# A change to a kernel

A Trainium2 kernel in Tile for eight cores. Each change is traced through the code before it is run; then its result is given, and at the end why.

## The kernel

This version passes the check below. Lines that stand in the diff are not repeated here, as marked.

~~~python
import math
import ml_dtypes
import numpy as np
import concourse.bass as bass
import concourse.tile as tile
from concourse import mybir
BF = mybir.dt.bfloat16
F32 = mybir.dt.float32
I16 = mybir.dt.int16
ACT = mybir.ActivationFunctionType
ALU = mybir.AluOpType
AX = mybir.AxisListType
P = 128
D = 512
DC = 4
E = 8
TWO_PI = 2.0 * math.pi
def input_shard_spec():
    return {"L0_attn_x": (("core_a", "core_b"), None, None)}
def _tables():
    ident = np.eye(P, dtype=np.float32)
    tri = np.triu(np.ones((P, P), np.float32))
    ones = np.ones((P, P), np.float32)
    msk = np.zeros((P, 2, 8, 4), np.float32)
    for half in range(2):
        for k in range(4):
            for h in range(8):
                msk[half * 64 + k * 8 + h, :, h, k] = 1.0
    selc = np.zeros((P, 2, P), np.float32)
    for p in range(2):
        for m in range(32):
            selc[p * 64 + m, p, m] = 1.0
# ... lines 33 to 63 stand in the diff
    out = outs[0]
    I = {k[3:]: v[tuple(slice(None) for _ in v.shape)] for k, v in ins.items()}
    cb_np, thc_np, core_np = _tables()
    t_cb = nc.inline_tensor(cb_np, name="t_cb")
    t_id = nc.inline_tensor(np.eye(P, dtype=np.float32), name="t_id")
    t_thc = nc.inline_tensor(thc_np, name="t_thc")
    t_core = nc.inline_tensor(core_np, name="t_core")
    import contextlib
    with contextlib.ExitStack() as st:
        sb = st.enter_context(tc.sbuf_pool(name="sb", bufs=1))
        wk = st.enter_context(tc.sbuf_pool(name="wk", bufs=2))
        sm = st.enter_context(tc.sbuf_pool(name="sm", bufs=4))
        psA = st.enter_context(tc.psum_pool(name="psA", bufs=2))
        psO = st.enter_context(tc.psum_pool(name="psO", bufs=2))
        psG = st.enter_context(tc.psum_pool(name="psG", bufs=2))
        def psa(name="a"):
            return psA.tile([P, 512], F32, name=name, tag="a")
        def pso():
            return psO.tile([P, 512], F32, name="o", tag="o")
        def psg():
# ... lines 84 to 124 stand in the diff
            f0 = g * 192
            n = 0
            while n < 24:
                f = f0 + n * 8
# ... lines 129 to 151 stand in the diff
        call = [sb.tile([P, 8, 64], F32, name=f"call{b}") for b in range(2)]
        omsg = [sb.tile([P, D], BF, name=f"omsg{b}") for b in range(2)]
        oall = [sb.tile([P, 8, D], BF, name=f"oall{b}") for b in range(2)]
        shared = [t[:] for t in (*zall, *call, *oall)]
        cc = st.enter_context(tc.collective(replica_groups=[list(range(8))], shared_outs=shared, sems=6))
        def bcast(slot, dst, src):
# ... lines 158 to 238 stand in the diff
            mv = sm.tile([P, 2], F32, name="mv")
            nc.vector.bn_aggr(mv[:], stt[:])
            rstd = sm.tile([P, 1], F32, name="rstd")
# ... lines 242 to 259 stand in the diff
            nc.vector.tensor_scalar(sneg[:], m8[:, 0:1], m8[:, 1:2], -0.5, op0=ALU.add, op1=ALU.mult)
            th = sm.tile([P, E], F32, name="th")
            nc.scalar.activation(th[:], lg[:, 0:E], ACT.Tanh, bias=sneg[:])
            nc.vector.tensor_scalar(th[:], th[:], 0.5, 0.5, op0=ALU.mult, op1=ALU.add)
            gt = sm.tile([P, 9], BF, name="gt")
            nc.vector.memset(gt[:, 8:9], 1.0)
            nc.vector.scalar_tensor_tensor(gt[:, 0:E], lg[:, 0:E], m8[:, 1:2], th[:], op0=ALU.is_ge, op1=ALU.mult)
            gps = psg()
            for e in range(E):
                nc.tensor.matmul(
# ... lines 270 to 342 stand in the diff
            tps = psa()
            tpb = tps[:].bitcast(BF)
            for c in range(DC):
                nc.tensor.transpose(tpb[:, c * P : c * P + P], xn[:, c * P : c * P + P], ident)
            xT = wk.tile([P, DC, P], BF, name="xTa")
            nc.vector.tensor_copy(xT[:], tpb[:, 0:512].rearrange("p (c t) -> p c t", c=DC))
            zp = psa()
            for o in range(3):
                w = 128 if o < 2 else 32
                for c in range(DC):
                    nc.tensor.matmul(
# ... lines 354 to 389 stand in the diff
            lp = sm.tile([P, 32], F32, name="lp")
# ... lines 391 to 397 stand in the diff
                    nc.tensor.matmul(
                        up[:, s * 512 : s * 512 + 512], kv[b][s * 64 : s * 64 + 64, i, :], thx[s * 64 : s * 64 + 64, i, :],
# ... lines 400 to 465 stand in the diff
                            skip_group_check=True,
                        )
                for i, qq in enumerate((qa[b], qb[b])):
                    nc.tensor.matmul(
                        yp[:, 0:384], qq[:, g, :], cw[i][:, g].rearrange("p n k -> p (n k)"), start=False, stop=i == 1,
                        skip_group_check=True,
                    )
# ... lines 473 to 478 stand in the diff
            nc.vector.tensor_tensor(yv[:], ysb[:, :, 0:24, :], ysb[:, :, 24:48, :], op=ALU.mult)
            nc.vector.tensor_tensor(yv[:], yv[:], th[:], op=ALU.mult)
            yf = yv[:].rearrange("p g n k -> p (g n k)")
            tpp = psa()
            tpb = tpp[:].bitcast(BF)
# ... lines 484 to 511 stand in the diff
~~~

## The check

Each version is built for the chip and then run in the instruction-level simulator with its race detector on. The run must end, and the outputs must be finite and agree with the reference within bounds. A version can fail by a data race, a semaphore race, a deadlock, NaN or inf, wrong values, a read of memory that it has not written, or a refusal by the build. The simulator fills memory that was never written with NaN and refuses most reads of bytes that still belong to an earlier tile. Tile gives a tile its slot at its first write; tiles of one tag take their slots in the order in which the code first writes them, while other ready work may be reordered; a deadlock over slots is found when the kernel is built.

## Change 1, to the kernel above

~~~diff
--- before.py
+++ after.py
@@ -33,31 +33,32 @@
             selc[p * 64 + 32 + m, p, 64 + m] = 1.0
     sel_a = np.zeros((P, 2, 8, 8), np.float32)
     sel_b = np.zeros((P, 2, 8, 8), np.float32)
-    for h in range(8):
-        sel_a[h, :, h, :] = 1.0
-        sel_b[h, 0, h, :] = -1.0
-        sel_b[h, 1, h, :] = 1.0
+    k8m = np.zeros((P, 8), np.float32)
+    for p in range(P):
+        h = p % 8
+        sel_a[p, :, h, :] = 1.0
+        sel_b[p, 0, h, :] = -1.0
+        sel_b[p, 1, h, :] = 1.0
+        k8m[p, (p // 8) % 8] = 1.0
     cb = np.concatenate(
-        [ident, tri, ones, msk.reshape(P, 64), selc.reshape(P, 256), sel_a.reshape(P, 128), sel_b.reshape(P, 128)],
+        [
+            ident, tri, ones, msk.reshape(P, 64), selc.reshape(P, 256), sel_a.reshape(P, 128), sel_b.reshape(P, 128), k8m
+        ],
         axis=1,
     ).astype(ml_dtypes.bfloat16)
     thc = np.zeros((32, 2, 64, 4), np.float32)
     thc[0] = 192.0
     thc[1, 0] = 0.25
     thc = thc.reshape(32, 512).astype(ml_dtypes.bfloat16)
-    core = np.zeros((8, P, 28), np.float32)
+    core = np.zeros((8, P, 6), np.float32)
     for c in range(8):
         par = c % 2
-        if par == 1:
-            core[c, :, c - 1] = 1.0
-        core[c, :, 8 + (c - par)] = 1.0
-        core[c, :, 8 + (c - par) + 1] = 1.0
-        if par == 0:
-            core[c, :, 16 + c + 1] = 1.0
+        core[c, :, 0] = float(par)
+        core[c, :, 1] = 1.0 - par
         for b in range(2):
             pos = (2 * b + par) * P + np.arange(P)
-            core[c, :, 24 + 2 * b] = -np.maximum(511.0 - pos, 0.0)
-            core[c, :, 25 + 2 * b] = -pos
+            core[c, :, 2 + 2 * b] = -np.maximum(511.0 - pos, 0.0)
+            core[c, :, 3 + 2 * b] = -pos
     return cb, thc, core
 def kernel(tc, ins, outs):
     nc = tc.nc
@@ -84,41 +85,61 @@
             return psG.tile([P, 1024], F32, name="g", tag="g")
         pid = nc.sync.partition_id()
         par = nc.sync.snap(pid % 2)
+        pv = nc.vector.partition_id()
+        mate = nc.vector.snap(pv + 1 - (pv % 2) * 2)
+        slope = sb.tile([P, 32], BF, name="slope")
+        nc.scalar.dma_start(out=slope[:, 0:28], in_=I["attn_decay_slopes"].unsqueeze(0).to_broadcast([P, 28]))
+        nc.scalar.dma_start(out=slope[:, 28:32], in_=I["attn_anchor_slopes"].unsqueeze(0).to_broadcast([P, 4]))
+        idf = sb.tile([P, P], F32, name="idf")
+        nc.scalar.dma_start(out=idf[:], in_=t_id[:, :])
         x0 = [sb.tile([P, D], BF, name=f"x0_{b}") for b in range(2)]
         xd = I["attn_x"]
         for b in range(2):
             nc.sync.dma_start(out=x0[b][:], in_=xd[0, bass.ds(par * P + b * 2 * P, P), :])
+        sw1 = sb.tile([P, DC, 512], BF, name="sw1")
+        sw2 = sb.tile([P, DC, 512], BF, name="sw2")
+        nc.sync.dma_start(out=sw1[:], in_=I["ffn_shared_w1"].rearrange("(c p) h -> p c h", p=P))
         cb = sb.tile([P, cb_np.shape[1]], BF, name="cb")
-        nc.scalar.dma_start(out=cb[:], in_=t_cb[:, :])
-        idf = sb.tile([P, P], F32, name="idf")
-        nc.scalar.dma_start(out=idf[:], in_=t_id[:, :])
-        core = sb.tile([P, 28], F32, name="core")
+        nc.gpsimd.dma_start(out=cb[:], in_=t_cb[:, :])
+        brow = sb.tile([20, P], BF, name="brow")
+        nc.gpsimd.dma_start(out=brow[0:16, :], in_=I["ffn_b1"].rearrange("e (c p) -> (e c) p", p=P))
+        nc.gpsimd.dma_start(out=brow[16:20, :], in_=I["ffn_shared_b1"].rearrange("(c p) -> c p", p=P))
+        gw = sb.tile([P, DC, E], BF, name="gw")
+        nc.gpsimd.dma_start(out=gw[:], in_=I["ffn_gate_w"].rearrange("(c p) e -> p c e", p=P))
+        core = sb.tile([P, 6], F32, name="core")
         nc.sync.dma_start(out=core[:], in_=t_core[bass.ds(pid, 1), :, :].rearrange("o p k -> (o p) k"))
+        nc.sync.dma_start(out=sw2[:], in_=I["ffn_shared_w2"].rearrange("(c p) h -> p c h", p=P))
         ident, tri, ones = cb[:, 0:128], cb[:, 128:256], cb[:, 256:384]
         msk = cb[:, 384:448]
         selc = [cb[:, 448 + 128 * p : 576 + 128 * p] for p in range(2)]
-        sel_a, sel_b = cb[0:8, 704:832], cb[0:8, 832:960]
-        gw = sb.tile([P, DC, E], BF, name="gw")
-        nc.scalar.dma_start(out=gw[:], in_=I["ffn_gate_w"].rearrange("(c p) e -> p c e", p=P))
-        brow = sb.tile([20, P], BF, name="brow")
-        nc.scalar.dma_start(out=brow[0:16, :], in_=I["ffn_b1"].rearrange("e (c p) -> (e c) p", p=P))
-        nc.scalar.dma_start(out=brow[16:20, :], in_=I["ffn_shared_b1"].rearrange("(c p) -> c p", p=P))
-        sw1 = sb.tile([P, DC, 512], BF, name="sw1")
-        sw2 = sb.tile([P, DC, 512], BF, name="sw2")
-        nc.sync.dma_start(out=sw1[:], in_=I["ffn_shared_w1"].rearrange("(c p) h -> p c h", p=P))
-        nc.sync.dma_start(out=sw2[:], in_=I["ffn_shared_w2"].rearrange("(c p) h -> p c h", p=P))
+        sel_a, sel_b, k8m = cb[:, 704:832], cb[:, 832:960], cb[:, 960:968]
         w1 = [sb.tile([P, DC, 256], BF, name=f"w1_{e}") for e in range(E)]
         w2 = [sb.tile([P, 2, 512], BF, name=f"w2_{e}") for e in range(E)]
         for e in range(E):
             nc.sync.dma_start(out=w1[e][:], in_=I["ffn_w1"][e].rearrange("(c p) h -> p c h", p=P))
             nc.sync.dma_start(out=w2[e][:], in_=I["ffn_w2"][e].rearrange("(c p) h -> p c h", p=P))
         b2s = sb.tile([9, 512], BF, name="b2s")
-        nc.scalar.dma_start(out=b2s[0:8, :], in_=I["ffn_b2"][:, :])
-        nc.scalar.dma_start(out=b2s[8:9, :], in_=I["ffn_shared_b2"].unsqueeze(0))
+        nc.gpsimd.dma_start(out=b2s[0:8, :], in_=I["ffn_b2"][:, :])
+        nc.gpsimd.dma_start(out=b2s[8:9, :], in_=I["ffn_shared_b2"].unsqueeze(0))
         wmem = sb.tile([P, DC, 288], BF, name="wmem")
         nc.sync.dma_start(out=wmem[:], in_=I["attn_W_mem"].rearrange("(c p) h -> p c h", p=P))
-        wq = wk.tile([P, DC, 512], BF, name="wq", tag="pt", bufs=4)
+        wq = sb.tile([P, DC, 512], BF, name="wq")
         nc.sync.dma_start(out=wq[:], in_=I["attn_W_q"].rearrange("(c p) h -> p c h", p=P))
+        crow = sb.tile([4, 288], BF, name="crow")
+        nc.gpsimd.dma_start(out=crow[:], in_=I["attn_conv_k"].rearrange("j o c -> (j o) c"))
+        sscale = sb.tile([32, 1], BF, name="sscale")
+        nc.gpsimd.dma_start(out=sscale[:], in_=I["attn_score_scale"].unsqueeze(1))
+        thr = sb.tile([P, 4, 8], BF, name="thr")
+        nc.vector.memset(thr[:], 0.0)
+        thd = I["attn_theta"].rearrange("a b k h m -> (a b k h) m").rearrange("(i s r) m -> s r i m", s=2, r=32)
+        for s in range(2):
+            nc.sync.dma_start(out=thr[s * 64 : s * 64 + 32, :, :], in_=thd[s])
+        thx = sb.tile([P, 4, 512], BF, name="thx")
+        wri = sb.tile([P, 2, 2, 48], BF, name="wri")
+        for i, nm in enumerate(("attn_W_re", "attn_W_im")):
+            nc.sync.dma_start(out=wri[:, i], in_=I[nm].rearrange("k h n -> (k h) n").rearrange("(c p) n -> p c n", p=P))
+        nrow = sb.tile([2, P], BF, name="nrow")
+        nc.gpsimd.dma_start(out=nrow[:], in_=I["attn_norm_scale"].rearrange("a b k h -> (a b k h)").rearrange("(c p) -> c p", p=P))
         wo = sb.tile([P, 6, 512], BF, name="wo")
         wod = I["attn_W_out"].rearrange("(g k n) d -> g n k d", k=8, n=24)
         for g in range(4):
@@ -129,23 +150,6 @@
                 cnt = min(24 - n, (P - f % P) // 8)
                 nc.sync.dma_start(out=wo[f % P : f % P + cnt * 8, f // P, :], in_=wod[g, n : n + cnt])
                 n += cnt
-        crow = sb.tile([4, 288], BF, name="crow")
-        nc.gpsimd.dma_start(out=crow[:], in_=I["attn_conv_k"].rearrange("j o c -> (j o) c"))
-        sscale = sb.tile([32, 1], BF, name="sscale")
-        nc.gpsimd.dma_start(out=sscale[:], in_=I["attn_score_scale"].unsqueeze(1))
-        slope = sb.tile([P, 32], BF, name="slope")
-        nc.gpsimd.dma_start(out=slope[:, 0:28], in_=I["attn_decay_slopes"].unsqueeze(0).to_broadcast([P, 28]))
-        nc.gpsimd.dma_start(out=slope[:, 28:32], in_=I["attn_anchor_slopes"].unsqueeze(0).to_broadcast([P, 4]))
-        thr = sb.tile([P, 4, 8], BF, name="thr")
-        nc.vector.memset(thr[:], 0.0)
-        thd = I["attn_theta"].rearrange("a b k h m -> (a b k h) m").rearrange("(i s r) m -> s r i m", s=2, r=32)
-        for s in range(2):
-            nc.gpsimd.dma_start(out=thr[s * 64 : s * 64 + 32, :, :], in_=thd[s])
-        wr = [wk.tile([8, 32, 48], BF, name=f"wr{i}", tag="pt", bufs=4) for i in range(2)]
-        nc.gpsimd.dma_start(out=wr[0][:], in_=I["attn_W_re"].rearrange("k h n -> h k n"))
-        nc.gpsimd.dma_start(out=wr[1][:], in_=I["attn_W_im"].rearrange("k h n -> h k n"))
-        nrow = sb.tile([32, 8], BF, name="nrow")
-        nc.gpsimd.dma_start(out=nrow[:], in_=I["attn_norm_scale"].rearrange("a b k h -> (a b k) h"))
         zmsg = [sb.tile([P, 9], BF, name=f"zmsg{b}") for b in range(2)]
         zall = [sb.tile([P, 8, 9], BF, name=f"zall{b}") for b in range(2)]
         cmsg = [sb.tile([P, 64], F32, name=f"cmsg{b}") for b in range(2)]
@@ -158,81 +162,14 @@
             cc.remote_dma_broadcast_einops(dst[:], src[:], remote_sem=cc.sems[slot], repeat="R p f -> S p R f")
             cc.wait_inc(cc.sems[slot], 16, acquire=[dst[:]])
         nhalf = sb.tile([P, 1], F32, name="nhalf")
-        nc.gpsimd.memset(nhalf[:], -0.5)
+        nc.vector.memset(nhalf[:], -0.5)
         ebase = sb.tile([P, 32], F32, name="ebase")
-        nc.gpsimd.memset(ebase[:], math.e)
-        for t in zmsg:
-            nc.gpsimd.memset(t[:], 0.0)
-        tp = psa()
-        tpb = tp[:].bitcast(BF)
-        nc.tensor.transpose(tpb[:, 0:20], brow[:], ident[0:20, 0:20])
-        b1c = sb.tile([P, 20], F32, name="b1c")
-        nc.vector.tensor_copy(b1c[:], tpb[:, 0:20])
-        logw = sb.tile([P, 2, 32], F32, name="logw")
+        nc.vector.memset(ebase[:], math.e)
         sp_a = sb.tile([P, 32], F32, name="sp_a")
         sp_b = sb.tile([P, 32], F32, name="sp_b")
-        nc.scalar.activation(sp_a[:], slope[:], ACT.Abs)
-        nc.scalar.activation(sp_a[:], sp_a[:], ACT.Exp, scale=-1.0)
+        nc.vector.scalar_tensor_tensor(sp_a[:], slope[:], -1.0, slope[:], op0=ALU.mult, op1=ALU.min)
+        nc.scalar.activation(sp_a[:], sp_a[:], ACT.Exp)
         nc.scalar.activation(sp_a[:], sp_a[:], ACT.Ln, bias=1.0)
-        nc.vector.tensor_scalar(sp_b[:], slope[:], 0.0, None, op0=ALU.max)
-        nc.vector.tensor_tensor(sp_a[:], sp_a[:], sp_b[:], op=ALU.add)
-        for b in range(2):
-            nc.vector.tensor_scalar(logw[:, b, 0:28], sp_a[:, 0:28], core[:, 24 + 2 * b : 25 + 2 * b], None, op0=ALU.mult)
-            nc.vector.tensor_scalar(logw[:, b, 28:32], sp_a[:, 28:32], core[:, 25 + 2 * b : 26 + 2 * b], None, op0=ALU.mult)
-        def setup_attn():
-            tp = psa()
-            tpb = tp[:].bitcast(BF)
-            for c in range(2):
-                nc.tensor.transpose(tpb[:, c * 16 : c * 16 + 4], crow[:, c * P : c * P + P], ident[0:4, 0:4])
-            nc.tensor.transpose(tpb[0:32, 32:36], crow[:, 256:288], ident[0:4, 0:4])
-            nc.tensor.transpose(tpb[0:8, 48:80], nrow[:], ident[0:32, 0:32])
-            ck = sb.tile([P, 3, 4], F32, name="ck")
-            for c in range(2):
-                nc.vector.tensor_copy(ck[:, c, :], tpb[:, c * 16 : c * 16 + 4])
-            nc.vector.tensor_scalar(ck[0:32, 2, :], tpb[0:32, 32:36], sscale[:], None, op0=ALU.mult)
-            nrm = sb.tile([8, 32], F32, name="nrm")
-            nc.vector.tensor_copy(nrm[:], tpb[0:8, 48:80])
-            dg = sb.tile([P, 4, 4, P], BF, name="dg")
-            for i in range(4):
-                for j in range(4):
-                    nc.gpsimd.tensor_scalar(dg[:, i, j, :], selc[i % 2], ck[:, i // 2, j : j + 1], None, op0=ALU.mult)
-            dgs = sb.tile([32, 4, 32], BF, name="dgs")
-            for j in range(4):
-                nc.gpsimd.tensor_scalar(dgs[:, j, :], ident[0:32, 0:32], ck[0:32, 2, j : j + 1], None, op0=ALU.mult)
-            thx = sb.tile([P, 4, 512], BF, name="thx")
-            for i in range(4):
-                nc.gpsimd.tensor_tensor(
-                    thx[:, i, :].rearrange("p (a m k) -> p a m k", a=16, m=8),
-                    msk.rearrange("p (a k) -> p a k", a=16).unsqueeze(2).to_broadcast([P, 16, 8, 4]),
-                    thr[:, i, :].unsqueeze(1).unsqueeze(3).to_broadcast([P, 16, 8, 4]),
-                    op=ALU.mult,
-                )
-            for s in range(2):
-                nc.gpsimd.dma_start(
-                    out=thx[s * 64 + 32 : s * 64 + 64, :, :], in_=t_thc[:, :].unsqueeze(1).to_broadcast([32, 4, 512])
-                )
-            wab = []
-            for i, sel in ((0, sel_a), (1, sel_b)):
-                wn = sb.tile([8, 4, 48, 8], BF, name=f"wn{i}", tag="wn")
-                for g in range(4):
-                    nc.gpsimd.tensor_tensor(
-                        wn[:, g].rearrange("p n k -> p k n"),
-                        wr[i][:, g * 8 : g * 8 + 8, :],
-                        nrm[:, g * 8 : g * 8 + 8].unsqueeze(2).to_broadcast([8, 8, 48]),
-                        op=ALU.mult,
-                    )
-                wx = sb.tile([P, 4, 48, 8], BF, name=f"wx{i}")
-                for g in range(4):
-                    w_ps = psa()
-                    nc.tensor.matmul(w_ps[:, 0:384], sel, wn[:, g].rearrange("p n k -> p (n k)"), start=True, stop=True)
-                    nc.scalar.copy(wx[:, g].rearrange("p n k -> p (n k)"), w_ps[:, 0:384])
-                wab.append(wx)
-            wqa = sb.tile([P, DC, 4, 2, 64], BF, name="wqa")
-            for dc in range(DC):
-                nc.gpsimd.tensor_copy(
-                    wqa[:, dc].rearrange("p g c f -> p g f c"), wq[:, dc, :].rearrange("p (g f c) -> p g f c", g=4, c=2)
-                )
-            return dg, dgs, thx, wab, wqa
         def layernorm(src, dst):
             stt = sm.tile([P, 6], F32, name="stt")
             nc.vector.bn_stats(stt[:], src[:])
@@ -242,18 +179,25 @@
             nc.vector.tensor_scalar(rstd[:], mv[:, 1:2], 1e-5, None, op0=ALU.add)
             nc.gpsimd.tensor_tensor(rstd[:], rstd[:], nhalf[:], op=ALU.pow)
             nc.vector.tensor_scalar(dst[:], src[:], mv[:, 0:1], rstd[:], op0=ALU.subtract, op1=ALU.mult)
-        def ffn_pre(xin, xT, gT, gB, b):
+        def ffn_pre(xin):
             xn = wk.tile([P, D], F32, name="xn")
             layernorm(xin, xn)
             tps = psa()
             for c in range(DC):
                 nc.tensor.transpose(tps[:, c * P : c * P + P], xn[:, c * P : c * P + P], idf[:])
-            x32 = wk.tile([P, DC, P], F32, name="x32")
-            nc.scalar.copy(xT[:, :, b * P : b * P + P], tps[:].rearrange("p (c t) -> p c t", c=DC))
-            nc.vector.tensor_copy(x32[:], tps[:].rearrange("p (c t) -> p c t", c=DC))
+            xT = wk.tile([P, DC, P], BF, name="xT")
+            xl = wk.tile([P, DC, P], BF, name="xl")
+            tv = tps[:].rearrange("p (c t) -> p c t", c=DC)
+            nc.scalar.copy(xT[:], tv)
+            nc.vector.tensor_tensor(xl[:], tv, xT[:], op=ALU.subtract)
+            return xT, xl
+        def ffn_gate(xT, xl):
             lg = psa()
-            for c in range(DC):
-                nc.tensor.matmul(lg[:, 0:E], x32[:, c, :], gw32[:, c, :], start=c == 0, stop=c == DC - 1)
+            for j, xx in enumerate((xT, xl)):
+                for c in range(DC):
+                    nc.tensor.matmul(
+                        lg[:, 0:E], xx[:, c, :], gw[:, c, :], start=j == 0 and c == 0, stop=j == 1 and c == DC - 1
+                    )
             m8 = sm.tile([P, 8], F32, name="m8")
             nc.vector.max(m8[:], lg[:, 0:E])
             sneg = sm.tile([P, 1], F32, name="sneg")
@@ -270,73 +214,114 @@
                     gps[:, e * P : e * P + P], gt[:, e : e + 1].to_broadcast([P, P]), ident, start=e % 4 == 0, stop=e % 4 == 3,
                     skip_group_check=True,
                 )
-            nc.vector.tensor_copy(gB[:, :, b * P : b * P + P], gps[:].rearrange("p (e t) -> p e t", e=E))
+            gB = wk.tile([P, E, P], BF, name="gB")
+            nc.vector.tensor_copy(gB[:], gps[:].rearrange("p (e t) -> p e t", e=E))
             gtp = psa()
             nc.tensor.transpose(gtp[:].bitcast(BF)[0:9, 0:P], gt[:], ident)
-            nc.vector.tensor_copy(gT[:, b * P : b * P + P], gtp[:].bitcast(BF)[0:9, 0:P])
-        def ffn_main(xT, gT, gB, blocks):
-            lo, n = blocks[0] * P, len(blocks) * P
-            acc = {b: pso() for b in blocks}
-            first = {b: True for b in blocks}
+            gT = wk.tile([9, P], BF, name="gT")
+            nc.vector.tensor_copy(gT[:], gtp[:].bitcast(BF)[0:9, 0:P])
+            return gT, gB
+        def ffn_main(xT, gT, gB):
+            acc = pso()
+            first = True
             for u in range(2 + E):
-                hs = wk.tile([P, 2, 256], BF, name="hs")
+                hs = wk.tile([P, 2, P], BF, name="hs", bufs=4)
                 hp = psa()
                 for hc in range(2):
                     for c in range(DC):
                         lhs = sw1[:, c, (u * 2 + hc) * P : (u * 2 + hc + 1) * P] if u < 2 else w1[u - 2][:, c, hc * P : hc * P + P]
-                        nc.tensor.matmul(
-                            hp[:, hc * 256 : hc * 256 + n], lhs, xT[:, c, lo : lo + n], start=c == 0, stop=c == DC - 1,
-                        )
+                        nc.tensor.matmul(hp[:, hc * P : hc * P + P], lhs, xT[:, c, :], start=c == 0, stop=c == DC - 1)
                 for hc in range(2):
                     col = 16 + u * 2 + hc if u < 2 else (u - 2) * 2 + hc
-                    nc.scalar.activation(hs[:, hc, 0:n], hp[:, hc * 256 : hc * 256 + n], ACT.Gelu, bias=b1c[:, col : col + 1])
+                    nc.scalar.activation(hs[:, hc, :], hp[:, hc * P : hc * P + P], ACT.Gelu, bias=b1c[:, col : col + 1])
                 if u >= 2:
-                    hg = wk.tile([P, 2, 256], BF, name="hg")
+                    hg = wk.tile([P, 2, P], BF, name="hg", bufs=4)
                     nc.vector.tensor_tensor(
-                        hg[:, :, 0:n], hs[:, :, 0:n], gB[:, u - 2, lo : lo + n].unsqueeze(1).to_broadcast([P, 2, n]), op=ALU.mult
+                        hg[:], hs[:], gB[:, u - 2, :].unsqueeze(1).to_broadcast([P, 2, P]), op=ALU.mult
                     )
                 else:
                     hg = hs
-                for bi, b in enumerate(blocks):
-                    for hc in range(2):
-                        rhs = sw2[:, u * 2 + hc, :] if u < 2 else w2[u - 2][:, hc, :]
-                        nc.tensor.matmul(acc[b][:], hg[:, hc, bi * P : bi * P + P], rhs, start=first[b], stop=False)
-                        first[b] = False
-            for b in blocks:
-                nc.tensor.matmul(acc[b][:], gT[:, b * P : b * P + P], b2s[:], start=False, stop=True)
+                for hc in range(2):
+                    rhs = sw2[:, u * 2 + hc, :] if u < 2 else w2[u - 2][:, hc, :]
+                    nc.tensor.matmul(acc[:], hg[:, hc, :], rhs, start=first, stop=False)
+                    first = False
+            nc.tensor.matmul(acc[:], gT[:], b2s[:], start=False, stop=True)
             return acc
-        gw32 = sb.tile([P, DC, E], F32, name="gw32")
-        nc.vector.tensor_copy(gw32[:], gw[:])
-        xT1 = sb.tile([P, DC, 256], BF, name="xT1", tag="xT")
-        gT1 = sb.tile([9, 256], BF, name="gT1", tag="gT")
-        gB1 = sb.tile([P, E, 256], BF, name="gB1", tag="gB")
+        tp0 = psa()
+        tpb0 = tp0[:].bitcast(BF)
+        nc.tensor.transpose(tpb0[:, 0:20], brow[:], ident[0:20, 0:20])
+        b1c = sb.tile([P, 20], F32, name="b1c")
+        nc.vector.tensor_copy(b1c[:], tpb0[:, 0:20])
+        xs = [ffn_pre(x0[b]) for b in range(2)]
+        gs = [ffn_gate(*xs[b]) for b in range(2)]
+        x1 = [sb.tile([P, D], F32, name=f"x1_{b}") for b in range(2)]
+        def ffn1(b):
+            acc = ffn_main(xs[b][0], *gs[b])
+            nc.vector.scalar_tensor_tensor(x1[b][:], acc[:], 0.5, x0[b][:], op0=ALU.mult, op1=ALU.add)
+        ffn1(0)
+        logw = sb.tile([P, 2, 32], F32, name="logw")
+        nc.vector.tensor_scalar(sp_b[:], slope[:], 0.0, None, op0=ALU.max)
+        nc.vector.tensor_tensor(sp_a[:], sp_a[:], sp_b[:], op=ALU.add)
         for b in range(2):
-            ffn_pre(x0[b], xT1, gT1, gB1, b)
-        acc = ffn_main(xT1, gT1, gB1, [0, 1])
-        dg, dgs, thx, wab, wqa = setup_attn()
-        x1 = [sb.tile([P, D], F32, name=f"x1_{b}") for b in range(2)]
-        for b in range(2):
-            nc.vector.scalar_tensor_tensor(x1[b][:], acc[b][:], 0.5, x0[b][:], op0=ALU.mult, op1=ALU.add)
+            nc.vector.tensor_scalar(logw[:, b, 0:28], sp_a[:, 0:28], core[:, 2 + 2 * b : 3 + 2 * b], None, op0=ALU.mult)
+            nc.vector.tensor_scalar(logw[:, b, 28:32], sp_a[:, 28:32], core[:, 3 + 2 * b : 4 + 2 * b], None, op0=ALU.mult)
         kv = [sb.tile([P, 4, P], BF, name=f"kv{b}") for b in range(2)]
+        zT = [sb.tile([P, 3, 131], BF, name=f"zT{b}") for b in range(2)]
         for b in range(2):
             nc.gpsimd.memset(kv[b][:], 1.0)
-        zT = [sb.tile([P, 3, 131], BF, name=f"zT{b}") for b in range(2)]
-        nc.gpsimd.memset(zT[0][:], 0.0)
-        nc.gpsimd.memset(zT[1][:], 0.0)
+            nc.gpsimd.memset(zT[b][:], 0.0)
+            nc.gpsimd.memset(zmsg[b][:], 0.0)
+        tp = psa()
+        tpb = tp[:].bitcast(BF)
+        for c in range(2):
+            nc.tensor.transpose(tpb[:, c * 16 : c * 16 + 4], crow[:, c * P : c * P + P], ident[0:4, 0:4])
+        nc.tensor.transpose(tpb[0:32, 32:36], crow[:, 256:288], ident[0:4, 0:4])
+        nc.tensor.transpose(tpb[:, 48:50], nrow[:], ident[0:2, 0:2])
+        ck = sb.tile([P, 3, 4], F32, name="ck")
+        for c in range(2):
+            nc.vector.tensor_copy(ck[:, c, :], tpb[:, c * 16 : c * 16 + 4])
+        nc.vector.tensor_scalar(ck[0:32, 2, :], tpb[0:32, 32:36], sscale[:], None, op0=ALU.mult)
+        nrm = sb.tile([P, 2], F32, name="nrm")
+        nc.vector.tensor_copy(nrm[:], tpb[:, 48:50])
+        dg = sb.tile([P, 4, 4, P], BF, name="dg")
+        for i in range(4):
+            for j in range(4):
+                nc.vector.tensor_scalar(dg[:, i, j, :], selc[i % 2], ck[:, i // 2, j : j + 1], None, op0=ALU.mult)
+        dgs = sb.tile([32, 4, 32], BF, name="dgs")
+        for j in range(4):
+            nc.vector.tensor_scalar(dgs[:, j, :], ident[0:32, 0:32], ck[0:32, 2, j : j + 1], None, op0=ALU.mult)
+        for i in range(4):
+            nc.gpsimd.tensor_tensor(
+                thx[:, i, :].rearrange("p (a m k) -> p a m k", a=16, m=8),
+                msk.rearrange("p (a k) -> p a k", a=16).unsqueeze(2).to_broadcast([P, 16, 8, 4]),
+                thr[:, i, :].unsqueeze(1).unsqueeze(3).to_broadcast([P, 16, 8, 4]),
+                op=ALU.mult,
+            )
+        for s in range(2):
+            nc.sync.dma_start(
+                out=thx[s * 64 + 32 : s * 64 + 64, :, :], in_=t_thc[:, :].unsqueeze(1).to_broadcast([32, 4, 512])
+            )
+        wab = [sb.tile([P, 4, 48, 8], BF, name=f"wx{i}") for i in range(2)]
+        for i, sel in ((0, sel_a), (1, sel_b)):
+            for c in range(2):
+                wn = wk.tile([P, 48, 8], BF, name="wn")
+                nc.vector.scalar_tensor_tensor(
+                    wn[:], wri[:, i, c, :].unsqueeze(2).to_broadcast([P, 48, 8]), nrm[:, c : c + 1],
+                    k8m.unsqueeze(1).to_broadcast([P, 48, 8]), op0=ALU.mult, op1=ALU.mult,
+                )
+                w_ps = psg()
+                for j in range(2):
+                    nc.tensor.matmul(
+                        w_ps[:, j * 512 : j * 512 + 384], sel[j * 64 : j * 64 + 64],
+                        wn[j * 64 : j * 64 + 64].rearrange("p n k -> p (n k)"), start=True, stop=True,
+                    )
+                nc.scalar.copy(
+                    wab[i][:, 2 * c : 2 * c + 2].rearrange("p g n k -> p g (n k)"),
+                    w_ps[:].rearrange("p (g f) -> p g f", g=2)[:, :, 0:384],
+                )
         qa = [sb.tile([P, 4, P], BF, name=f"qa{b}") for b in range(2)]
         qb = [sb.tile([P, 4, P], BF, name=f"qb{b}") for b in range(2)]
-        feat = [wk.tile([P, 8, 512], BF, name=f"feat{b}", tag="fs") for b in range(2)]
-        fp = [sb.tile([P, 8, 512], BF, name=f"fp{b}") for b in range(2)]
-        m0, m1, h1 = core[:, 0:8], core[:, 8:16], core[:, 16:24]
-        def msum(dst, parts, f):
-            tmp = sm.tile([P, 8 * 64 * 2], F32, name="mtmp", bufs=1)
-            n = len(parts)
-            tv = tmp[:, 0 : n * 8 * f].rearrange("p (r f) -> p r f", f=f)
-            for i, (al, mk) in enumerate(parts):
-                nc.vector.tensor_tensor(
-                    tv[:, i * 8 : i * 8 + 8, :], al[:], mk.unsqueeze(2).to_broadcast([P, 8, f]), op=ALU.mult
-                )
-            nc.vector.tensor_reduce(dst, tv.rearrange("p r f -> p f r"), axis=AX.X, op=ALU.add)
+        m_odd, m_even = core[:, 0:1], core[:, 1:2]
         def attn_z(b):
             xn = wk.tile([P, D], BF, name="xna")
             layernorm(x1[b], xn)
@@ -354,36 +339,31 @@
                         zp[0:w, o * P : o * P + P], wmem[:, c, o * P : o * P + w], xT[:, c, :], start=c == 0 and o == 0,
                         stop=c == DC - 1 and o == 2, skip_group_check=True,
                     )
-            nc.vector.tensor_copy(zT[b][:, 0:2, 3:131], zp[:, 0:256].rearrange("p (o t) -> p o t", o=2))
-            nc.vector.tensor_copy(zT[b][0:32, 2, 3:131], zp[0:32, 256:384])
-            nc.vector.tensor_copy(zmsg[b][:].rearrange("p (o t) -> p o t", o=3), zT[b][:, :, 128:131])
+            zv = zp[:, 0:384].rearrange("p (o t) -> p o t", o=3)
+            zm = zmsg[b][:].rearrange("p (o t) -> p o t", o=3)
+            nc.vector.tensor_copy(zm[:, 0:2], zv[:, 0:2, 125:128])
+            nc.vector.tensor_copy(zm[0:32, 2], zv[0:32, 2, 125:128])
             bcast(b, zall[b], zmsg[b])
+            nc.vector.tensor_copy(zT[b][:, 0:2, 3:131], zv[:, 0:2])
+            nc.scalar.copy(zT[b][0:32, 2, 3:131], zv[0:32, 2])
             qp = psa()
             for g in range(4):
                 for c in range(DC):
                     nc.tensor.matmul(
-                        qp[:, g * P : g * P + P], wqa[:, c, g].rearrange("p c f -> p (c f)"), xT[:, c, :],
+                        qp[:, g * P : g * P + P], wq[:, c, g * P : g * P + P].rearrange("p (f c) -> p c f", c=2), xT[:, c, :],
                         start=c == 0 and g == 0, stop=c == DC - 1 and g == 3, skip_group_check=True,
                     )
             qv = qp[:].rearrange("p (g t) -> p g t", g=4)
             nc.scalar.copy(qa[b][:], qv)
-            nc.scalar.copy(qb[b][0:64], qv[64:128])
-            nc.scalar.copy(qb[b][64:128], qv[0:64])
-            return xT
+            nc.vector.tensor_copy(qb[b][0:64], qv[64:128])
+            nc.vector.tensor_copy(qb[b][64:128], qv[0:64])
+        fps = [[None] * 4, [None] * 4]
         def attn_feat(b):
-            halo = sm.tile([P, 9], F32, name="halo")
-            msum(halo[:], [(zall[0], m0)] if b == 0 else [(zall[1], m0), (zall[0], h1)], 9)
-            nc.vector.tensor_copy(zT[b][:, :, 0:3], halo[:].rearrange("p (o t) -> p o t", o=3))
-            cp = psa()
-            for i in range(4):
-                for j in range(4):
-                    nc.tensor.matmul(
-                        cp[:, i * P : i * P + P], dg[:, i, j, :], zT[b][:, i // 2, j : j + P], start=i == 0 and j == 0,
-                        stop=i == 3 and j == 3, skip_group_check=True,
-                    )
-            cv = cp[:].rearrange("p (i t) -> p i t", i=4)
-            for s in range(2):
-                nc.scalar.activation(kv[b][s * 64 : s * 64 + 32], cv[s * 64 : s * 64 + 32], ACT.Copy, scale=1.0 / TWO_PI)
+            hz = zT[b][:, :, 0:3]
+            zsel = [zall[i][:, bass.ds(mate, 1), :].rearrange("p a (o t) -> p (a o) t", o=3) for i in range(2)]
+            nc.vector.tensor_scalar(hz, zsel[b], m_odd, None, op0=ALU.mult)
+            if b == 1:
+                nc.vector.scalar_tensor_tensor(hz, zsel[0], m_even, hz, op0=ALU.mult, op1=ALU.add)
             sp = psa()
             for j in range(4):
                 nc.tensor.matmul(sp[:, 0:32], zT[b][0:32, 2, j : j + P], dgs[:, j, :], start=j == 0, stop=j == 3)
@@ -391,7 +371,19 @@
             nc.vector.tensor_scalar(lp[:], sp[:, 0:32], 20.0, -20.0, op0=ALU.min, op1=ALU.max)
             nc.vector.tensor_tensor(lp[:], lp[:], logw[:, b, :], op=ALU.add)
             pw = sb.tile([P, 32], BF, name=f"pw{b}")
-            nc.gpsimd.tensor_tensor(pw[:], ebase[:], lp[:], op=ALU.pow)
+            for i in range(4):
+                sl = slice(i * 8, i * 8 + 8)
+                nc.gpsimd.tensor_tensor(pw[:, sl], ebase[:, sl], lp[:, sl], op=ALU.pow)
+            cp = psa()
+            for i in range(4):
+                for j in range(4):
+                    nc.tensor.matmul(
+                        cp[:, i * P : i * P + P], dg[:, i, j, :], zT[b][:, i // 2, j : j + P], start=i == 0 and j == 0,
+                        stop=i == 3 and j == 3, skip_group_check=True,
+                    )
+            cv = cp[:].rearrange("p (i t) -> p i t", i=4)
+            nc.scalar.activation(kv[b][0:32], cv[0:32], ACT.Copy, scale=1.0 / TWO_PI)
+            nc.vector.tensor_scalar(kv[b][64:96], cv[64:96], 1.0 / TWO_PI, None, op0=ALU.mult)
             for i in range(4):
                 up = psg()
                 for s in range(2):
@@ -400,66 +392,73 @@
                         start=True, stop=True,
                     )
                 u16 = up[:].bitcast(I16).rearrange("p (f t) -> p f t", t=2)[:, :, 0]
-                nc.scalar.activation(
-                    feat[b][:, 2 * i : 2 * i + 2, :].rearrange("p a f -> p (a f)"), u16, ACT.Sin, scale=TWO_PI / 65536.0
-                )
-            for a in range(8):
-                nc.vector.tensor_tensor(
-                    fp[b][:, a, :].rearrange("p (f k) -> p f k", k=4),
-                    feat[b][:, a, :].rearrange("p (f k) -> p f k", k=4),
-                    pw[:, a * 4 : a * 4 + 4].unsqueeze(1).to_broadcast([P, P, 4]),
-                    op=ALU.mult,
-                )
+                ft = wk.tile([P, 2, 512], BF, name="feat", bufs=3)
+                nc.scalar.activation(ft[:].rearrange("p a f -> p (a f)"), u16, ACT.Sin, scale=TWO_PI / 65536.0)
+                fp = sb.tile([P, 2, 512], BF, name=f"fp{b}_{i}")
+                for a in range(2):
+                    nc.vector.tensor_tensor(
+                        fp[:, a, :].rearrange("p (f k) -> p f k", k=4),
+                        ft[:, a, :].rearrange("p (f k) -> p f k", k=4),
+                        pw[:, i * 8 + a * 4 : i * 8 + a * 4 + 4].unsqueeze(1).to_broadcast([P, P, 4]),
+                        op=ALU.mult,
+                    )
+                fps[b][i] = fp
             tp = psa()
             for k in range(32):
                 nc.tensor.matmul(
-                    tp[:, k : k + 1], fp[b][:, k // 4, :].rearrange("p (f k) -> p f k", k=4)[:, :, k % 4], ones[:, 0:1],
-                    start=k == 0, stop=False, skip_group_check=True,
+                    tp[:, k : k + 1], fps[b][k // 8][:, (k // 4) % 2, :].rearrange("p (f k) -> p f k", k=4)[:, :, k % 4],
+                    ones[:, 0:1], start=k == 0, stop=False, skip_group_check=True,
                 )
             nc.tensor.matmul(tp[:, 32:64], ones, pw[:], start=False, stop=False, skip_group_check=True)
             nc.tensor.matmul(tp[:, 64:96], tri, pw[:], start=False, stop=True, skip_group_check=True)
             nc.vector.tensor_copy(cmsg[b][:], tp[:, 0:64])
             bcast(2 + b, call[b], cmsg[b])
-            return tp
-        def attn_out(b, tp):
+            dl = sm.tile([P, 32], F32, name="dl")
+            nc.vector.tensor_copy(dl[:], tp[:, 64:96])
+            return dl
+        def attn_out(b, dl):
             pa = [None] * 4
-            S = wk.tile([P, 32, P], BF, name=f"S{b}", tag="fs")
             for g in range(4):
                 cp = psg()
                 for k8 in range(8):
-                    k = g * 8 + k8
-                    nc.tensor.matmul(
-                        cp[:, k8 * P : k8 * P + P], fp[b][:, k // 4, :].rearrange("p (f k) -> p f k", k=4)[:, :, k % 4], tri,
+                    nc.tensor.matmul(
+                        cp[:, k8 * P : k8 * P + P],
+                        fps[b][g][:, k8 // 4, :].rearrange("p (f k) -> p f k", k=4)[:, :, k8 % 4], tri,
                         start=k8 % 4 == 0, stop=k8 % 4 == 3, skip_group_check=True,
                     )
-                sv = S[:, g * 8 : g * 8 + 8, :]
-                nc.scalar.copy(sv, cp[:].rearrange("p (k t) -> p k t", k=8))
-                pp = wk.tile([P, 2, 8, P], BF, name="pt", tag="pt", bufs=4)
+                sv = wk.tile([P, 8, P], BF, name="S", bufs=3)
+                nc.scalar.copy(sv[:], cp[:].rearrange("p (k t) -> p k t", k=8))
+                pp = wk.tile([P, 2, 8, P], BF, name="pt", bufs=5)
                 for qi, qq in enumerate((qa[b], qb[b])):
-                    nc.vector.tensor_tensor(pp[:, qi], sv, qq[:, g, :].unsqueeze(1).to_broadcast([P, 8, P]), op=ALU.mult)
+                    nc.vector.tensor_tensor(pp[:, qi], sv[:], qq[:, g, :].unsqueeze(1).to_broadcast([P, 8, P]), op=ALU.mult)
                 pa[g] = pp
             car = sm.tile([P, 64], F32, name="car")
-            msum(car[:], [(call[0], m0)] if b == 0 else [(call[0], m1), (call[1], m0)], 64)
+            csel = [call[i][:, bass.ds(mate, 1), :].rearrange("p a f -> p (a f)") for i in range(2)]
+            if b == 1:
+                pre = sm.tile([P, 64], F32, name="pre")
+                nc.vector.tensor_tensor(pre[:], csel[0], cmsg[0][:], op=ALU.add)
+                nc.vector.scalar_tensor_tensor(car[:], csel[1], m_odd, pre[:], op0=ALU.mult, op1=ALU.add)
+            else:
+                nc.vector.tensor_scalar(car[:], csel[0], m_odd, None, op0=ALU.mult)
             carb = sm.tile([P, 32], BF, name="carb")
             nc.vector.tensor_copy(carb[:], car[:, 0:32])
+            den = sm.tile([P, 32], F32, name="den")
+            nc.vector.tensor_tensor(den[:], dl[:], car[:, 32:64], op=ALU.add)
+            nc.vector.tensor_scalar(den[:], den[:], 1e-4, None, op0=ALU.max)
+            nc.vector.reciprocal(den[:], den[:])
             cw = []
             for i in range(2):
                 cwt = wk.tile([P, 4, 48, 8], BF, name=f"cw{i}", bufs=1)
-                for g in range(4):
-                    nc.vector.tensor_tensor(
-                        cwt[:, g], wab[i][:, g], carb[:, g * 8 : g * 8 + 8].unsqueeze(1).to_broadcast([P, 48, 8]), op=ALU.mult
-                    )
+                nc.vector.tensor_tensor(
+                    cwt[:], wab[i][:],
+                    carb[:].rearrange("p (g k) -> p g k", g=4).unsqueeze(2).to_broadcast([P, 4, 48, 8]), op=ALU.mult
+                )
                 cw.append(cwt)
-            den = sm.tile([P, 32], F32, name="den")
-            nc.vector.tensor_tensor(den[:], tp[:, 64:96], car[:, 32:64], op=ALU.add)
-            nc.vector.tensor_scalar(den[:], den[:], 1e-4, None, op0=ALU.max)
-            nc.vector.reciprocal(den[:], den[:])
-            yv = wk.tile([P, 4, 24, 8], BF, name="yv")
             ysb = wk.tile([P, 4, 48, 8], BF, name="ysb", bufs=1)
             for g in range(4):
                 yp = psa()
                 yk = yp[:, 0:384].rearrange("p (n k) -> p n k", k=8)
-                for i, qq in enumerate((qa[b], qb[b])):
+                for i in range(2):
                     for k8 in range(8):
                         nc.tensor.matmul(
                             yk[:, :, k8], pa[g][:, i, k8, :], wab[i][:, g, :, k8], start=i == 0 and k8 == 0, stop=False,
@@ -473,6 +472,7 @@
                 nc.vector.tensor_tensor(
                     ysb[:, g], yk, den[:, g * 8 : g * 8 + 8].unsqueeze(1).to_broadcast([P, 48, 8]), op=ALU.mult
                 )
+            yv = wk.tile([P, 4, 24, 8], BF, name="yv")
             th = wk.tile([P, 4, 24, 8], BF, name="thy")
             nc.scalar.activation(th[:], ysb[:, :, 24:48, :], ACT.Tanh, scale=0.5)
             nc.vector.tensor_scalar(th[:], th[:], 0.5, 0.5, op0=ALU.mult, op1=ALU.add)
@@ -484,28 +484,28 @@
             for c in range(6):
                 nc.tensor.transpose(tpb[:, c * P : c * P + P], yf[:, c * P : c * P + P], ident)
             yT = wk.tile([P, 6, P], BF, name="yT")
-            nc.scalar.copy(yT[:], tpb[:, 0:768].rearrange("p (c t) -> p c t", c=6))
+            nc.vector.tensor_copy(yT[:], tpb[:, 0:768].rearrange("p (c t) -> p c t", c=6))
             op = pso()
             for c in range(6):
                 nc.tensor.matmul(op[:], yT[:, c, :], wo[:, c, :], start=c == 0, stop=c == 5)
-            x2 = x1[b]
-            nc.vector.tensor_tensor(x2[:], op[:], x1[b][:], op=ALU.add)
-            return x2
-        for b in range(2):
-            attn_z(b)
-        tps = [attn_feat(b) for b in range(2)]
-        x2 = [attn_out(b, tps[b]) for b in range(2)]
-        xT2 = sb.tile([P, DC, 256], BF, name="xT2", tag="xT")
-        gT2 = sb.tile([9, 256], BF, name="gT2", tag="gT")
-        gB2 = sb.tile([P, E, 256], BF, name="gB2", tag="gB")
-        for b in range(2):
-            ffn_pre(x2[b], xT2, gT2, gB2, b)
-        acc = ffn_main(xT2, gT2, gB2, [0, 1])
-        for b in range(2):
-            nc.vector.scalar_tensor_tensor(omsg[b][:], acc[b][:], 0.5, x2[b][:], op0=ALU.mult, op1=ALU.add)
+            nc.vector.tensor_tensor(x1[b][:], op[:], x1[b][:], op=ALU.add)
+        def ffn2(b):
+            xx = ffn_pre(x1[b])
+            gg = ffn_gate(*xx)
+            acc = ffn_main(xx[0], *gg)
+            nc.vector.scalar_tensor_tensor(omsg[b][:], acc[:], 0.5, x1[b][:], op0=ALU.mult, op1=ALU.add)
             bcast(4 + b, oall[b], omsg[b])
             for pr in range(2):
                 nc.sync.dma_start(
                     out=out[:, (2 * b + pr) * P : (2 * b + pr + 1) * P, :].rearrange("a p d -> p a d"),
                     in_=oall[b][:].rearrange("p (a r) d -> p a r d", r=2)[:, :, pr, :],
                 )
+        attn_z(0)
+        dl0 = attn_feat(0)
+        attn_out(0, dl0)
+        ffn1(1)
+        attn_z(1)
+        dl1 = attn_feat(1)
+        attn_out(1, dl1)
+        ffn2(0)
+        ffn2(1)
~~~

### Trace

1. Hunks, in order.
   - Tables: `sel_a`/`sel_b` fill 128 rows, `k8m` is added, and `core` shrinks from 28 columns to 6.
   - Loads: a vector register `mate`; DMAs change queue; `wq` leaves tag `pt`; `wri` replaces `wr`; `nrow` becomes [2, 128].
   - Setup: `setup_attn` is removed and inlined later; softplus is rewritten.
   - FFN: runs per block, with `xT`, `xl`, `gB`, `gT` in `wk`; the gate uses a bf16 high and low part.
   - Attention: `msum` becomes dynamic reads of `zall` and `call`; `feat`, `fp`, `S` split by group; `pt` gets 5 slots.
   - Tail: per-block order, with broadcast slots now 0, 2, 1, 3, 4, 5.

2. Constant offsets. Widths 128+128+128+64+256+128+128+8 give 968. `sel_a` is 704:832, `sel_b` 832:960, and `k8m = cb[:, 960:968]` is the last 8. In `core`, columns 0 and 1 are the parities; `core[:, 2 + 2 * b : 3 + 2 * b]` reads columns 2 and 4, and `3 + 2 * b` reads 3 and 5, as the table writes them. These agree.

3. Does the expansion of W_re still give the same `wab`? `wri` row p of chunk c holds k = 16c + p//8 and h = p%8. `nrow` [2, 128] transposed into `tpb[:, 48:50]` gives `nrm[p, c]` = scale of flat index 128c+p, the same (k, h). `wn[p, n, k8]` is nonzero only for k8 = (p//8)%8.
   - c=0, j=0: rows 0..63, k 0..7, group 0.
   - c=0, j=1: rows 64..127, k 8..15, group 1.
   - c=1, j=1: k 24..31, group 3.
   - `sel` sums over rows with p%8 equal to the output's h; one row per k8 survives. The copy writes groups `2 * c : 2 * c + 2` from columns 0:384 and 512:896. The values match the removed code.

4. Could those two row tiles collide in a PSUM bank? The K=64 operands start at partitions 0 and 64, so they are different row tiles. The Trainium skill's PSUM page says different row tiles must not write one bank at the same time. `w_ps` is 1024 fp32, so `j * 512` puts j=0 in one 2 KiB bank and j=1 in the next. A slot's next user waits for `nc.scalar.copy`. PSUM totals 2+2+4 = 8 banks, unchanged. No collision.

5. Does `mate` pick the right core? `pv + 1 - (pv % 2) * 2`: 0 gives 1, 1 gives 0, 6 gives 7, 7 gives 6. Every concrete value is within 0..7. A naive interval would be -1..8; whether the builder forms one is not shown. All users (`zsel`, `csel`) are `nc.vector` instructions, matching the register's engine.
   - Halo b=0: only odd cores, from core c-1. `zsel[0]` times `m_odd` is that.
   - Halo b=1: odd takes `zall[1]` of c-1, even takes `zall[0]` of c+1. The second instruction adds `m_even * zsel[0]`. Equal.
   - Carry b=1: the old `m1` covered both members of the pair. `csel[0] + cmsg[0]` is mate plus self; `call[1]` is added for odd only. Equal, and `cmsg[0]` is an `sb` tile that nothing overwrites.

6. Is anything received read before arrival, or never written? `bcast` keeps its own semaphore per slot and `wait_inc(cc.sems[slot], 16, acquire=[dst[:]])`. `attn_z(0)` fills `zall[0]` before `attn_feat(0)`; `attn_z(1)` fills `zall[1]` before `attn_feat(1)`. All cores execute the same sequence, so no core waits for a message that another sends only after it. Slot numbers are out of order, but each is used once. `zmsg` is memset whole, then `zm[:, 0:2]` and `zm[0:32, 2]` overwrite with columns 125:128, the same tokens as `zT` 128:131. Closed by those writes.

7. Uninitialised PSUM: `zp` columns 256:384 exist only on partitions 0..31. The new reads are `zv[:, 0:2]` and `zv[0:32, 2]`; none touches rows 32 and up of o=2. `zT` rows there hold the memset zero and zero halo. `kv` rows 32:64 and 96:128 stay 1.0, while 0:32 and 64:96 are written by ScalarE and VectorE.

8. Deadlock over slots. `xs` and `gs` hold two `xT`, `xl`, `gT`, `gB`, with two slots each. The third of each is in `ffn2(0)`, after `ffn1(0)` and `ffn1(1)` have used the earlier ones in code order. `pa` holds four `pt` of five; the sixth allocation (block 1, g=1) waits for block 0's g=0 product matmuls, earlier in code. `feat` and `S` with three slots are consumed within their iteration. `psa` users hold at most one or two at once: `sp` ends at `lp`, and `tp` now ends at `dl`. No cycle.

9. Space, in bytes per partition.
   - `sb`: about 126,800 for the large tiles: weights `w1`+`w2` 32,768, `oall` 16,384, `fps` 16,384, `sw` 8,192, the rest about 53,000; small tiles add about 1,200.
   - `wk`: 4,096 for `xn`, 4,096 for `xT`/`xl`, 4,096 for `gB`, 512 for `gT`, 4,096 for `hs`/`hg`, 4,096 for `xna`/`xTa`, 1,536 for `wn`, 6,144 each for `feat`, `S` and `cw`, 20,480 for `pt`, 3,072 for `ysb`, 9,216 for `yv`/`thy`/`yT`, in all 73,728.
   - `sm`: about 4,700.
   - The sum is about 206,400, against about 212,992 usable. The old version also carried `mtmp`, `wqa`, `x32` and the shared `fs` tag, so this is not larger. It fits.

10. Legality of operands.
   - Queues: `thr`, `wri` and `slope` move from GpSimd to SP/ACT, which by the Trainium skill's DMA page cannot cast. Input dtypes are not printed; every weight already on SP lands in a bf16 tile, which indicates bf16 inputs. `t_thc` is cast to bf16 explicitly.
   - `wq[...].rearrange("p (f c) -> p c f", c=2)` is a stationary operand of shape [128, 2, 64] with step 2. Its 128 columns come in the order the old `wqa` had. Two free dims encode; whether the builder demands a flat view is not shown.
   - `cwt` uses free dims 4, 48, 8 with a zero step: three free dims. `wn` uses two.
   - GpSimd gets no PSUM operand: its work is `thx`, `pow` and memsets.
   - `xl` takes one PSUM and one SBUF input, which is allowed.

11. Numerics. `xT + xl` carries about 16 mantissa bits times bf16 `gw`, which is already exact, so expert selection shifts by about 1e-5 at worst. Softplus: min(-x, x) = -|x|, then Exp, Ln with bias 1, plus max(x, 0); unchanged. `fps[b][k // 8][:, (k // 4) % 2]` maps k=13 to i=1, a=1, column 1; the old index was 3 = 2·1+1. Equal.

12. Same-bank groups: `hp` runs hc=0 to its stop before hc=1 starts. The second start clears bits, not data, and the first sum is complete. `acc` starts once through `first`.

13. No fault follows from the traced code. The riskiest new access is the dynamic `zall[i][:, bass.ds(mate, 1), :]`; the `acquire=[dst[:]]` wait and the 0..7 values close it. Residual doubt lies with the two-dim stationary view and the unseen input dtypes. The forecast is that the version will pass.

Verdict before the run: it passes the check (chance of passing: 77 in 100).

### Result

The version was refused by the build.

~~~text
AssertionError: matmul: the stationary operand (lhsT) lowers to [[2048, 128], [1, 2], [2, 64]], which must be a [K, M] pattern with exactly one free dimension (got 3 dims including the partition dim); slice or rearrange lhsT so its free dims merge (the compiler back end: "RHS AP can only have one free dimension")
~~~

## Trying a fix

Step 10 of the trace left this open: the two-dim stationary view. `[2048, 128]` is the partition dim of `wq`, and `[1, 2], [2, 64]` are `c` and `f` of the rearranged slice; these cannot merge, as `c` steps 1 and `f` steps 2. The repair must feed 64 even columns, then 64 odd ones, as single-dim operands.

~~~diff
--- before.py
+++ after.py
@@ -350,8 +350,10 @@
             for g in range(4):
                 for c in range(DC):
-                    nc.tensor.matmul(
-                        qp[:, g * P : g * P + P], wq[:, c, g * P : g * P + P].rearrange("p (f c) -> p c f", c=2), xT[:, c, :],
-                        start=c == 0 and g == 0, stop=c == DC - 1 and g == 3, skip_group_check=True,
-                    )
+                    for s in range(2):
+                        nc.tensor.matmul(
+                            qp[s * 64 : s * 64 + 64, g * P : g * P + P],
+                            wq[:, c, g * P : g * P + P].rearrange("p (f s) -> p f s", s=2)[:, :, s], xT[:, c, :],
+                            start=c == 0 and g == 0, stop=c == DC - 1 and g == 3, skip_group_check=True,
+                        )
             qv = qp[:].rearrange("p (g t) -> p g t", g=4)
             nc.scalar.copy(qa[b][:], qv)
~~~

Each stationary operand now has one free dim, step 2 and count 64, as the `fps` operands have with step 4. The halves land on partitions 0:64 and 64:128, so `qa` and `qb` read the old order. Each half's first start clears only its own two quadrants, and no space is added. The new risk is the output at partition 64. The dynamic `mate` slice and the unseen input dtypes may hide a second refusal. Chance of passing: 72 in 100.

The patched version was refused by the build.

~~~text
IndexError: For AP AP { tensor: Py(0x7f3075d98400), offset: Int(0), ap: BoxedI64Pairs([[72, 128], [9, 8], [1, 9]]), const_val: None, runtime_checks: RuntimeChecks(None), dep_tracking_offset: None }, index DynSlice(start=RuntimeValue(val=BinaryOp(left=RuntimeValue(val=BinaryOp(left=RuntimeValue(val=RegisterHandle(name="DVE_tmp_partition_id_114", engine=DVE), min_val=0, max_val=7, guaranteed_mod_val=0, out_of_modulus=1), right=RuntimeValue(val=1, min_val=1, max_val=1, guaranteed_mod_val=0, out_of_modulus=1), op=add), min_val=1, max_val=8, guaranteed_mod_val=0, out_of_modulus=1), right=RuntimeValue(val=BinaryOp(left=RuntimeValue(val=BinaryOp(left=RuntimeValue(val=RegisterHandle(name="DVE_tmp_partition_id_114", engine=DVE), min_val=0, max_val=7, guaranteed_mod_val=0, out_of_modulus=1), right=RuntimeValue(val=2, min_val=2, max_val=2, guaranteed_mod_val=0, out_of_modulus=2), op=python_mod), min_val=0, max_val=1, guaranteed_mod_val=0, out_of_modulus=1), right=RuntimeValue(val=2, min_val=2, max_val=2, guaranteed_mod_val=0, out_of_modulus=2), op=mult), min_val=0, max_val=2, guaranteed_mod_val
~~~

### A second try, on top of the first

The first fault is gone: the stationary refusal no longer appears, and another that it hid now shows. The pattern `[[72, 128], [9, 8], [1, 9]]` is `zall[i]`, indexed by `bass.ds(mate, 1)`. The message, cut before its end, prints `pv` as 0 to 7, `pv + 1` as 1 to 8 and the product `(pv % 2) * 2` as 0 to 2. Subtracting the ranges as if independent gives -1 to 8, while the 8 rows allow 0 to 7. The true values stay inside, but the bounds forget that both terms share one `pv`. The change's line for `mate` set this off, and `csel` uses the same register. The repair must supply the same partner in a form whose bounds are 0 to 7. Doing it at `mate` cures both users without weakening the index check.

~~~diff
--- before.py
+++ after.py
@@ -87,5 +87,5 @@
         par = nc.sync.snap(pid % 2)
         pv = nc.vector.partition_id()
-        mate = nc.vector.snap(pv + 1 - (pv % 2) * 2)
+        mate = nc.vector.snap((pv + 1 + (pv % 2) * 6) % 8)
         slope = sb.tile([P, 32], BF, name="slope")
         nc.scalar.dma_start(out=slope[:, 0:28], in_=I["attn_decay_slopes"].unsqueeze(0).to_broadcast([P, 28]))
~~~

Even cores get `pv + 1`; odd ones get `pv + 7` modulo 8, which is `pv - 1`: 1 gives 0 and 7 gives 6. The sum lies in 1 to 14 and the modulo bounds it by 0 to 7, so a slice of one fits eight rows. Only operators already used for this register appear. The risk left is what lies behind this refusal: input dtypes on the moved DMAs, the later `csel` view, space, and the simulated values. Chance of passing: 71 in 100.

The patched version passed the check.

The run confirms that both refusals are gone and that the values agree; the patched version was not run on a chip. The patch cures both faults and keeps `wq` without a copy. It gives up the single 128-column operand: each block now issues 32 query matmuls in place of 16. Each hunk was needed to get past its own refusal. No other printed stationary operand has two unmergeable free dims, and `csel` is mended through `mate`.

## Why change 1 failed

Two rules decide the case. The first is stated in the build's message; the second is read from the bounds that the other message prints for each operator, since that message is cut before the bounds of the difference. Outside the `DoubleRow` modes, a stationary operand must lower to exactly one free dimension. A dynamic index is judged by bounds carried from operator to operator, with no memory that two terms share a register. Before the change, `wqa` held the columns as one run, and `msum` read all eight rows under masks, so no register indexed `zall` or `call`.

On a chip. The build refuses this version, so no program exists and nothing reaches a chip.

The trace in hindsight. Step 10 reached the exact operand and described it: "a stationary operand of shape [128, 2, 64] with step 2". It then said "Two free dims encode; whether the builder demands a flat view is not shown", a claim made without a rule for the stationary slot, and its first half is false there: the message allows exactly one free dimension. The printed code pointed the other way: the passing kernel flattened with `wqa[:, c, g].rearrange("p c f -> p (c f)")`, and the removed setup spent four `nc.gpsimd.tensor_copy` instructions on making that possible.

Step 5 likewise worked out the interval -1..8 and set it aside, and step 13 let "the 0..7 values close it". The values settle what a run would read; the build judges by the bounds that it derives. Step 13's "No fault follows from the traced code" was therefore false as well: both refusals follow from lines that the trace had read.

To carry over. When a change removes a layout copy and hands the raw weight to a matmul as its stationary operand through a permuting `rearrange`, write out the step and count of each free dim and check that they merge into one. When it turns a masked read into a register-indexed one, carry the bounds through each operator as well as the true values, and write the index so that the bounds fit the tensor.
